# A change to a kernel

A Trainium2 kernel in raw Bass. Each change is traced through the code before it is run; then its result is given, and at the end why.

## The inputs

The reference program's inputs, by name, type and shape:

~~~text
x: float32 [6250, 256]
src: int32 [200000]
dst: int32 [200000]
L0_gnn_W: float32 [512, 256]
L0_gnn_b: float32 [256]
L0_mix_Wqkv: float32 [256, 768]
L0_mix_Wout: float32 [256, 256]
L0_mix_gamma: float32 [256]
L0_ffn_router_w: float32 [8, 256]
L0_ffn_w1: float32 [8, 256, 256]
L0_ffn_b1: float32 [8, 256]
L0_ffn_w2: float32 [8, 256, 256]
L0_ffn_b2: float32 [8, 256]
~~~

## The kernel

This version passes the check below. Parts that the changes do not touch are left out, as marked.

~~~python
from contextlib import ExitStack
import concourse.bass as bass
from concourse import mybir
F32 = mybir.dt.float32
F16 = mybir.dt.float16
I32 = mybir.dt.int32
U32 = mybir.dt.uint32
ALU = mybir.AluOpType
ACT = mybir.ActivationFunctionType
AX = mybir.AxisListType
P = 128
NODES = 6250
EDGES = 200000
D = 256
KC = D // P
HEADS = 8
DH = D // HEADS
EXPERTS = 8
LN_EPS = 1e-5
# ... lines 20 to 25 stand in the diff
EDGES_PER_NODE = EDGES // NODES
ZONE_TILES = 16
ZONE_NODES = ZONE_TILES * P // EDGES_PER_NODE
ZONE_BACK = (P - ZONE_NODES) // 2
TILES = BLOCKS * P * EDGES_PER_NODE // P
ZONES = TILES // ZONE_TILES
SUM_COLS = NODES_PAD + P
GROUP = 7
GROUPS = BLOCKS // GROUP
RING = 32
# ... lines 36 to 46 stand in the diff
TURN_PERIODS = 8
TURNS = 5
# ... lines 49 to 55 stand in the diff
C_MASK = 512
# ... lines 57 to 69 stand in the diff
TURN_STEPS = steps(TURN_PERIODS, TURN_TILES, TURN_TILES / (TURN_PERIODS * EXPERTS))
LAST_STEPS = steps(LAST_PERIODS, LAST_TILES, 3.5)[:-1]
def zones_ended(tiles):
# ... lines 73 to 79 stand in the diff
def b2_order():
    return [("zone", z) for k in range(B2_BLOCKS) for z in zones_ended(b2_tiles(k))]
def main_order(plan, heads):
    order = []
    for m, e, tiles in plan:
        if e == 0:
            order.append(("logits", m))
        if e == 2:
            order.append(("combine", m))
            if m in heads:
# ... lines 90 to 98 stand in the diff
class Uses:
    def __init__(self, base, order):
        self.base, self.at, self.count = base, {name: n for n, name in enumerate(order)}, len(order)
    def __getitem__(self, name):
        return self.base + self.at[name]
USES_B1 = len(b1_order())
USES_B2 = len(b2_order())
# ... lines 106 to 112 stand in the diff
HEAD0 = [("q", 0), ("context", 0), ("zone", 0), ("zone", 1), ("tokens", 0), ("logits", 0)]
BASE_MAIN = BASE_HEAD0 + len(HEAD0)
BASE_LAST = BASE_MAIN + TURNS * USES_TURN
LAST_ORDER = main_order(LAST_STEPS, range(LAST_PERIODS - 1))
class Block_:
    def __init__(self, number, half, parity):
        self.n, self.half, self.par = number, half, parity
# ... lines 120 to 122 left out
def gps_kernel(nc, x, src, dst, gnn_w, gnn_b, wqkv, wout, gamma, router_wt, w1, b1t, w2, b2, consts, out):
    with ExitStack() as ctx:
        def sb(name, cols, dt=F32, rows=P):
            return ctx.enter_context(nc.sbuf_tensor("sb_" + name, [rows, cols], dt))
        def bank(name):
            return ctx.enter_context(nc.psum_tensor("ps_" + name, [P, 512], F32))
        def sem(name):
            return ctx.enter_context(nc.semaphore(name))
        table = nc.dram_tensor("xn_table", [NODES_PAD, 2 * D], F16, kind="Internal").ap()
        xnt_dram = nc.dram_tensor("xn_transposed", [BLOCKS * P, D], F32, kind="Internal").ap()
        kv_dram = nc.dram_tensor("keys_values", [NODES_PAD, 2 * D], F32, kind="Internal").ap()
        zone_sum = [bank("zone0"), bank("zone1")]
        turned = bank("turned")
# ... lines 136 to 146 stand in the diff
        w_nb = sb("w_nb", KC * D)
        w_out = sb("w_out", KC * D)
        w_mix = sb("w_mix", KC * D)
        bias_row = sb("bias_row", D)
# ... lines 151 to 163 left out
        zone_deg = sb("zone_deg", ZONES + 3)
# ... lines 165 to 167 left out
        small = sb("small", 256)
        small_i = sb("small_i", 32, I32)
# ... lines 170 to 176 left out
        w_kv3 = w_kv[:, :].rearrange("p (k c) -> p k c", k=KC)
# ... lines 178 to 183 left out
        xn_all = arena[:, :].rearrange("p (b d) -> p b d", d=D)
        WE = EXPERTS * KC * D
# ... lines 186 to 189 left out
        def halves(ap):
            return ap.rearrange("p (k c) -> p k c", k=KC)
        def by_head(ap):
            return ap.rearrange("p (h c) -> p h c", h=HEADS)
        late = 2 * WE
        xnt = [buf(arena, n, late) for n in (0, 1)]
        x_in = [buf(arena, n, late) for n in (2, 3)]
        out_sb = [buf(arena, n, late) for n in (4, 5)]
        self_part, q_soft, gathered = (buf(arena, n, late) for n in (6, 7, 8))
        g_out, g_square, mixed, partly, x_mid = (buf(arena, n, late) for n in (9, 10, 11, 12, 13))
        tokens = buf(arena, 14, late)
# ... lines 201 to 207 left out
        xn_b = buf(stage, 0)
        xnt_b = [buf(stage, 1), buf(stage, 2)]
        kv_b = [stage[:, 3 * D:5 * D], stage[:, 5 * D:7 * D]]
        k_max = buf(stage, 7)
        k_max_row = buf(stage, 8)
        k_max_wide = buf(stage, 9)
        ctx_sb = buf(stage, 10)
        ctx_t = buf(stage, 11)
        k_b = [buf(arena, n, late) for n in range(4, 4 + KV_BUFS)]
        v_first = late + (4 + KV_BUFS) * D
        v_b = [arena[:, v_first + n * (D + KC):v_first + (n + 1) * (D + KC)].rearrange("p (k c) -> p k c", k=KC)
               for n in range(KV_BUFS)]
        mean_var = small[:, 42:56].rearrange("p (b c) -> p b c", c=2)
        var_eps = small[:, 56:63]
        half_v = small[:, 63:70]
        rstd7 = [small[:, 216:223], small[:, 223:230]]
        shift7 = [small[:, 230:237], small[:, 237:244]]
        far_max = small[:, 84:85]
        k_col = small[:, 85:87]
# ... lines 227 to 233 stand in the diff
        sq_var = small[:, 118:120]
        inv_norms = small[:, 120:122]
        h2 = small[:, 122:124]
        st6b = small[:, 124:130]
        mvb = small[:, 130:132]
        var_b = small[:, 132:133]
        inv_b = small[:, 133:134]
        h_b = small[:, 134:135]
# ... lines 242 to 273 left out
        zone_added = sem("zone_added")
        turn_filled, turn_read = sem("turn_filled"), sem("turn_read")
        pre_idx, pre_landed = sem("pre_idx"), sem("pre_landed")
# ... lines 277 to 283 stand in the diff
        k_chain = sem("k_chain")
        k_landed = [sem(f"k_landed{n}") for n in range(KV_BUFS)]
        k_shifted, k_exped, context_summed = sem("k_shifted"), sem("k_exped"), sem("context_summed")
# ... lines 287 to 291 left out
        sums_staged = sem("sums_staged")
# ... lines 293 to 297 left out
        hidden_act = sem("hidden_act")
        expert_filled = sem("expert_filled")
        expert_added = sem("expert_added")
# ... lines 301 to 307 stand in the diff
                sp.sem_inc(s, 16)
            x_rows = x.rearrange("(b p) d -> p b d", p=P)
            for g in range(GROUPS):
                sp.dma_start(xn_all[:, g * GROUP:(g + 1) * GROUP, :],
                             x_rows[:, g * GROUP:(g + 1) * GROUP, :]).then_inc(x_landed[g], 16)
                if g == 1:
                    sp.dma_start(far[:, :].bitcast(I32), dst).then_inc(dst_landed, 16)
            sp.dma_start(cst[:, :], consts).then_inc(const_landed, 16)
# ... lines 316 to 329 left out
            for g in range(GROUPS):
                sp.wait_ge(lo_made, g + 1)
                sp.dma_start(table_rows[:, g * GROUP:(g + 1) * GROUP, :],
                             rows16_of(g)).then_inc(rows_stored[g % 2], 16)
                if g == GROUPS // 2:
# ... lines 335 to 360 stand in the diff
                keys = kv_dram[bass.ds(b * P, rows), 0:D]
                values = kv_dram[bass.ds(b * P, rows), D:2 * D].rearrange("p (k c) -> p k c", k=KC)
                sp.dma_start(k_b[n][0:rows], keys).then_inc(k_landed[n], 16)
                sp.dma_start(v_b[n][0:rows, :, 0:P], values).then_inc(k_landed[n], 16)
            def load_block(b):
                sp.dma_start(xnt[b.par], xnt_dram[bass.ds(b.n * P, P), :]).then_inc(xnt_landed[b.par], 16)
                sp.dma_start(x_in[b.par], x[bass.ds(b.n * P, P), :]).then_inc(xin_landed[b.par], 16)
# ... lines 368 to 371 left out
            with sp.Fori(0, B2_TURNS - 1) as i:
                for k in range(B2_BLOCKS):
                    sp.wait_ge(context_summed, i * B2_BLOCKS + k + 1)
                    load_kv(i * B2_BLOCKS + k + KV_BUFS, k % KV_BUFS)
            for b in range(BLOCKS - 1 - B2_BLOCKS, BLOCKS - KV_BUFS):
                sp.wait_ge(context_summed, b + 1)
# ... lines 378 to 436 left out
        def _(pe):
# ... lines 438 to 440 left out
            def sum_tile(tile0, ring0, zone0, j):
                bank_ = zone_sum[(j // ZONE_TILES) % 2]
                oh = onehot3[:, j % OH_RING, :]
                rows = ring3[:, j % RING, :]
                first, last = j % ZONE_TILES == 0, j % ZONE_TILES == ZONE_TILES - 1
                if first:
                    pe.wait_ge(zone_copied, zone0 + j // ZONE_TILES + 1)
                pe.wait_ge(landed[j % RING], (ring0 + j // RING + 1) * 16)
                pe.wait_ge(onehot_made, tile0 + j + 1)
                pe.matmul(bank_[:, 0:D], oh, rows[:, 0:D], start=first, stop=False, skip_group_check=True)
                pe.matmul(bank_[:, 0:D + 1], oh, rows[:, D:2 * D + 1], start=False, stop=last,
                          skip_group_check=True).then_inc(tiles_used, 1)
            def turn(use, ins, width):
                pe.wait_ge(turn_read, use)
                for k in range(KC):
                    t = pe.transpose(turned[:, k * P:(k + 1) * P], ins[:, k * P:(k + 1) * P], eye)
                return t
# ... lines 458 to 464 left out
            with pe.If(some_far > 0):
                with pe.Fori(0, ZONES) as z:
                    pe.wait_ge(pre_landed, (z + 1) * (16 * ZONE_TILES))
                    stand_alone(pe, passed)
                    with pe.Fori(0, BLOCKS) as w:
                        n = z * BLOCKS + w
                        pe.wait_ge(pre_onehots, n + 1)
                        for j in range(ZONE_TILES):
# ... lines 473 to 475 left out
                            mm = pe.matmul(zone_sum[0][:, 0:D + 1], oh, rows[:, D:2 * D + 1], start=False,
                                           stop=j == ZONE_TILES - 1, skip_group_check=True)
                        mm.then_inc(pre_summed, 1)
                        pe.wait_ge(pre_copied, n + 1)
                        pe.wait_ge(pre_added, n + 1)
                        for k in range(KC):
                            t = pe.transpose(turned[:, k * P:(k + 1) * P], zone_sb[0][:, k * P:(k + 1) * P], eye)
# ... lines 483 to 506 stand in the diff
            turn(USE_KMAX_ROW, k_max_wide, D).then_inc(turn_filled, 1)
            pe.wait_ge(turn_read, USE_KMAX_ROW + 1)
            for c in range(KC):
                pe.matmul(expert[c][:, 0:P + 1], zeros[:, 0:P], zeros[:, :], start=True, stop=False,
                          skip_group_check=True)
            def add_context(b, n, rows=P, stop=False):
                pe.wait_ge(k_exped, b + 1)
                for c in range(KC):
                    mm = pe.matmul(expert[c][:, 0:P + 1], k_b[n][0:rows, c * P:(c + 1) * P],
                                   v_b[n][0:rows, c, :], start=False, stop=stop, skip_group_check=True)
# ... lines 517 to 526 stand in the diff
            def project(b):
                pe.wait_ge(xnt_landed[b.par], b.half * 16 + 16)
                if not b.first:
                    pe.wait_ge(proj_read, 2 * b.n)
                for c in range(KC):
                    mm = pe.matmul(proj[:, :], halves(xnt[b.par])[:, c, :], w_aq3[:, c, :],
                                   start=c == 0, stop=c == KC - 1)
                mm.then_inc(proj_filled, 1)
            def turn_q(b, use):
                pe.wait_ge(q_ready, b.n + 1)
                pe.wait_ge(sums_staged, b.n + 1)
# ... lines 538 to 544 stand in the diff
                pe.wait_ge(turn_read, use + 1)
                pe.wait_ge(proj_read, 2 * b.n + 1)
                for c in range(KC):
                    pe.matmul(proj[:, 0:D], halves(gathered)[:, c, :], w_nb3[:, c, :],
                              start=c == 0, stop=c == KC - 1, skip_group_check=True)
                for c in range(KC):
                    mm = pe.matmul(proj[:, D:2 * D], halves(q_turned[:, 0:D])[:, c, :], w_mix3[:, c, :],
                                   start=c == 0, stop=c == KC - 1, skip_group_check=True)
                mm.then_inc(proj_filled, 1)
            def turn_tokens(b, use):
                pe.wait_ge(tokens_ready, b.n + 1)
                turn(use, tokens, D).then_inc(turn_filled, 1)
            def route(b, use):
                pe.wait_ge(turn_read, use)
                for c in range(KC):
                    mm = pe.matmul(turned[:, 0:EXPERTS], halves(tokens_t[b.par])[:, c, :], router3[:, c, :],
# ... lines 561 to 570 left out
            def up(b, e):
                pe.wait_ge(hidden_act, b.n * EXPERTS + e + 1)
                for j in range(KC):
                    for c in range(KC):
                        mm = pe.matmul(hidden[e % 2][:, j * P:(j + 1) * P],
# ... lines 576 to 578 left out
            def down(n, e):
                pe.wait_ge(hidden_act, n + 3)
                pe.wait_ge(expert_added, n + 1)
                for c in range(KC):
                    mm = pe.matmul(expert[e % 2][:, 0:D], halves(act_h[e % 2])[:, c, :], w2_sb[:, e, c, :],
                                   start=c == 0, stop=c == KC - 1, skip_group_check=True)
                mm.then_inc(expert_filled, 1)
            def step(b, nxt, m, e, tiles, uses, tile0, ring0, zone0):
                for j in tiles:
                    sum_tile(tile0, ring0, zone0, j)
                if e == 0:
                    pe.wait_ge(turn_read, uses["logits", m])
# ... lines 591 to 597 left out
                up(b, e)
                if nxt:
                    if e == 0:
# ... lines 601 to 612 stand in the diff
                for j in HEAD0_PARTS[n]:
                    sum_tile(HEAD0_TILE, HEAD0_TILE // RING, HEAD0_TILE // ZONE_TILES, j)
            project(b0)
# ... lines 616 to 619 left out
            turn(uses0["context", 0], ctx_sb, D).then_inc(turn_filled, 1)
            sum_part(1)
            pe.wait_ge(turn_read, uses0["context", 0] + 1)
            pe.wait_ge(proj_read, 1)
            for c in range(KC):
                mm = pe.matmul(proj[:, c * D:(c + 1) * D], halves(ctx_t)[:, c, :], w_out3[:, c, :],
                               start=True, stop=True, skip_group_check=True)
            mm.then_inc(mix_filled, 1)
# ... lines 628 to 635 left out
            with pe.Fori(0, TURNS) as s:
                uses = Uses(s * USES_TURN + BASE_MAIN, main_order(TURN_STEPS, range(TURN_PERIODS + 1)))
                for m, e, tiles in TURN_STEPS:
                    b, nxt = (block_at(s * TURN_PERIODS, s * (TURN_PERIODS // 2), n) for n in (m, m + 1))
# ... lines 640 to 642 left out
            first, tile0 = TURNS * TURN_PERIODS, TILES - LAST_TILES
            for m, e, tiles in LAST_STEPS:
                b, nxt = (block_at(first, first // 2, n) for n in (m, m + 1))
                step(b, nxt if nxt.n < BLOCKS else None, m, e, tiles, Uses(BASE_LAST, LAST_ORDER), tile0,
                     tile0 // RING, tile0 // ZONE_TILES)
            down(BLOCKS * EXPERTS - 1, EXPERTS - 1)
        @block.scalar
# ... lines 650 to 655 stand in the diff
                    xb = xn_all[:, g * GROUP + b, :]
                    ins = act.activation(xb, xb, ACT.Identity, bias=shift7[g % 2][:, b:b + 1],
                                         scale=rstd7[g % 2][:, b:b + 1])
                ins.then_inc(xn_made, 1)
# ... lines 660 to 662 left out
                act.activation(rows16_of(g)[:, :, 0:D], xn_all[:, g * GROUP:(g + 1) * GROUP, :],
                               ACT.Copy).then_inc(hi_made, 1)
            act.wait_ge(flag_made, 1)
            some_far = act.value_load(flag[0:1, 0:1], min_val=0, max_val=P * NODES_PAD)
            with act.If(some_far > 0):
                with act.Fori(0, ZONES * BLOCKS) as n:
                    act.wait_ge(pre_summed, n + 2)
                    act.wait_ge(pre_added, n + 1)
                    act.activation(zone_sb[0][:, :], zone_sum[0][:, 0:D + 1], ACT.Copy).then_inc(pre_copied, 1)
                act.wait_ge(pre_added, ZONES * BLOCKS + 1)
            def copy_zone(tile0, zone0, z):
                act.wait_ge(tiles_used, tile0 + (z + 1) * ZONE_TILES + RING)
                act.wait_ge(zone_added, zone0 + z + 1)
                act.activation(zone_sb[z % 2][:, :], zone_sum[z % 2][:, 0:D + 1],
# ... lines 677 to 697 stand in the diff
            with act.Fori(0, B2_TURNS) as i:
# ... lines 699 to 705 stand in the diff
                act.activation(q_soft, q_soft, ACT.Exp).then_inc(q_exped, 1)
            def copy_q(b, use):
                act.wait_ge(turn_filled, use + 1)
                act.activation(q_turned, turned[:, 0:D + 1], ACT.Copy).then_inc(turn_read, 1)
            def copy_tokens(b, use):
                act.wait_ge(turn_filled, use + 1)
                act.activation(tokens_t[b.par], turned[:, 0:D], ACT.Copy).then_inc(turn_read, 1)
            def gelu(b, e):
                act.wait_ge(hidden_filled, b.n * EXPERTS + e + 1)
                act.wait_ge(expert_filled, b.n * EXPERTS + e + 1)
                for j in range(KC):
                    ins = act.activation(halves(act_h[e % 2])[:, j, :], hidden[e % 2][:, j * P:(j + 1) * P],
                                         ACT.Gelu, bias=b1_col[:, e * KC + j:e * KC + j + 1])
                ins.then_inc(hidden_act, 1)
# ... lines 720 to 744 left out
            with act.Fori(0, TURNS) as s:
                uses = Uses(s * USES_TURN + BASE_MAIN, main_order(TURN_STEPS, range(TURN_PERIODS + 1)))
                for m, e, tiles in TURN_STEPS:
                    b, nxt = (block_at(s * TURN_PERIODS, s * (TURN_PERIODS // 2), n) for n in (m, m + 1))
                    step(b, nxt, m, e, tiles, uses, s * TURN_TILES + MAIN_TILE,
                         s * (TURN_TILES // ZONE_TILES) + MAIN_TILE // ZONE_TILES)
            first, tile0 = TURNS * TURN_PERIODS, TILES - LAST_TILES
            for m, e, tiles in LAST_STEPS:
                b, nxt = (block_at(first, first // 2, n) for n in (m, m + 1))
# ... lines 754 to 756 left out
        def _(dve):
            dve.sem_inc(zone_added, 2)
            dve.sem_inc(expert_added, 2)
            dve.sem_inc(pre_added, 1)
            class Chain:
                def __init__(self, done, before, links=0):
                    self.done, self.before, self.links = done, before, links
                def link(self, ins, meanwhile=None):
                    self.links += 1
                    ins.then_inc(self.done, 1)
                    if meanwhile:
                        next(meanwhile, None)
                    dve.wait_ge(self.done, self.before + self.links)
            def rsqrt(chain, v, y, h, bits, meanwhile=None):
                chain.link(dve.tensor_scalar(bits, v.bitcast(I32), 1, None, ALU.logical_shift_right), meanwhile)
                chain.link(dve.tensor_scalar(y.bitcast(I32), bits, -1.0, float(RSQRT_MAGIC), ALU.mult, ALU.add),
                           meanwhile)
                for _ in range(3):
                    chain.link(dve.tensor_tensor(h, v, y, ALU.mult), meanwhile)
                    chain.link(dve.scalar_tensor_tensor(out=h, in0=h, scalar=-0.5, in1=y, op0=ALU.mult,
# ... lines 777 to 782 stand in the diff
            dve.memset(far_deg[:, :], 0.0)
            def take_stats(g):
                dve.wait_ge(x_landed[g], 16)
                for b in range(GROUP):
                    ins = dve.bn_stats(stats[g % 2][:, 6 * b:6 * b + 6], xn_all[:, g * GROUP + b, :])
                    if b == GROUP - 1:
                        ins.then_inc(stats_made, 1)
                    yield
            below, outside = (ring[:, :].bitcast(F32)[:, n * TILES:(n + 1) * TILES] for n in (0, 1))
            def place_edges():
# ... lines 793 to 795 left out
                dve.tensor_tensor(rel[:, :], dst_i, rel[:, :].bitcast(I32), ALU.subtract).then_inc(far_chain, 1)
# ... lines 797 to 820 left out
            for g in range(GROUPS):
# ... lines 822 to 827 left out
                for b in range(GROUP):
                    ins = dve.bn_aggr(mean_var[:, b, :], stats[g % 2][:, 6 * b:6 * b + 6])
# ... lines 830 to 832 left out
                dve.scalar_tensor_tensor(out=shift7[g % 2], in0=mean_var[:, :, 0], scalar=-1.0, in1=rstd7[g % 2],
                                         op0=ALU.mult, op1=ALU.mult).then_inc(rstd_made, 1)
                for _ in meanwhile:
                    pass
# ... lines 837 to 842 stand in the diff
            dve.wait_ge(turn_filled, USE_FLAG + 1)
            dve.tensor_copy(small[0:1, 244:245], turned[0:1, 0:1]).then_inc(turn_read, 1)
            dve.wait_ge(turn_read, USE_FLAG + 1)
            dve.tensor_copy(flag[0:1, 0:1], small[0:1, 244:245]).then_inc(flag_made, 1)
# ... lines 847 to 852 left out
            with dve.If(some_far > 0):
                with dve.Fori(0, ZONES) as z:
                    dve.tensor_scalar(far_now[:, :], far[:, bass.ds(z * ZONE_TILES, ZONE_TILES)], -1.0, None,
                                      ALU.add).then_inc(pre_chain, 1)
                    with dve.Fori(0, BLOCKS) as w:
# ... lines 858 to 860 left out
                        for j in range(ZONE_TILES):
                            ins = make_onehot(j, far_now[:, j:j + 1])
# ... lines 863 to 876 left out
            def add_zone(uses, zone0, z, zone_expr):
                dve.wait_ge(turn_filled, uses["zone", z] + 1)
                dve.wait_ge(zone_added, zone0 + z + 2)
                window = sums3[:, :, bass.ds(zone_expr * ZONE_NODES, P)]
                dve.tensor_tensor(window, turned3, window, ALU.add).then_inc(turn_read, 1)
                dve.tensor_copy(zone_deg[:, bass.ds(zone_expr + 1, 1)],
                                zone_sb[z % 2][:, D:D + 1]).then_inc(zone_added, 1)
            def copy_rel(tile0, tiles, copies):
                dve.wait_ge(onehot_made, tile0 + LEAD)
                dve.tensor_copy(rel_now[:, 0:tiles], rel[:, bass.ds(tile0 + LEAD, tiles)]).then_inc(rel_copied, 1)
                dve.wait_ge(rel_copied, copies)
            for t in range(LEAD):
                tile_onehot(t, rel[:, t:t + 1], t)
# ... lines 890 to 906 stand in the diff
                ins = dve.memset(v_b[n][:, :, P:P + 1], 1.0)
            chain.link(ins)
            dve.wait_ge(turn_filled, USE_KMAX_COL + 1)
            dve.tensor_reduce(k_col, turned3, AX.X, ALU.max).then_inc(turn_read, 1)
            dve.wait_ge(turn_read, USE_KMAX_COL + 1)
# ... lines 912 to 914 left out
            dve.wait_ge(turn_filled, USE_KMAX_ROW + 1)
            dve.tensor_copy(k_max_row, turned[:, 0:D]).then_inc(turn_read, 1)
            dve.wait_ge(turn_read, USE_KMAX_ROW + 1)
            def shift_keys(b, uses_before, n, rows=P):
                dve.wait_ge(k_landed[n], uses_before * 32 + 32)
                dve.tensor_tensor(k_b[n][0:rows], k_b[n][0:rows], k_max_row[0:rows],
# ... lines 921 to 928 stand in the diff
                        tile_onehot(tile0 + j + LEAD, rel_now[:, j:j + 1], (j + LEAD) % OH_RING)
                    for z in zones_ended(b2_tiles(k)):
                        add_zone(uses, zone0, z, zone0 + z)
# ... lines 932 to 942 left out
            def soften_q(b):
# ... lines 944 to 947 left out
                dve.tensor_tensor(by_head(q_soft), by_head(q_soft),
                                  q_sum.unsqueeze(2).to_broadcast([P, HEADS, DH]), ALU.mult).then_inc(q_ready, 1)
            def stage_sums(b):
                dve.wait_ge(zone_added, ZONES + 2 if isinstance(b.n, int) and b.n == BLOCKS - 1 else b.n * 2 + 5)
# ... lines 952 to 958 stand in the diff
                chain.link(dve.tensor_tensor(inv_deg, q_turned[:, D:D + 1], far_deg[:, bass.ds(b.n, 1)], ALU.add),
                           meanwhile)
                chain.link(dve.tensor_scalar(inv_deg, inv_deg, 1.0, None, ALU.max), meanwhile)
                chain.link(dve.reciprocal(inv_deg, inv_deg), meanwhile)
                return chain
            def take_parts(b, chain, meanwhile=None):
# ... lines 965 to 970 left out
                dve.scalar_tensor_tensor(out=mixed, in0=proj[:, D:2 * D], scalar=mv[:, 0:1], in1=gamma_row[:, :],
                                         op0=ALU.subtract, op1=ALU.mult).then_inc(proj_read, 1)
                chain.link(dve.tensor_scalar(g_out, g_out, 0.0, None, ALU.max), meanwhile)
                chain.link(dve.tensor_tensor_reduce(g_square, g_out, g_out, 1.0, 0.0, ALU.mult, ALU.add,
# ... lines 975 to 983 stand in the diff
                chain.link(dve.scalar_tensor_tensor(out=x_mid, in0=mixed, scalar=inv_norms[:, 1:2], in1=partly,
                                                    op0=ALU.mult, op1=ALU.add), meanwhile)
            def make_tokens(b, chain, meanwhile=None):
                chain.link(dve.bn_stats(st6b, x_mid), meanwhile)
# ... lines 988 to 998 stand in the diff
                dve.wait_ge(turn_filled, use + 1)
                dve.tensor_copy(logits, turned[:, 0:EXPERTS]).then_inc(turn_read, 1)
                dve.wait_ge(turn_read, use + 1)
# ... lines 1002 to 1040 left out
            def step(b, nxt, m, e, tiles, uses, tile0, zone0, heads):
# ... lines 1042 to 1048 left out
                if nxt:
# ... lines 1050 to 1054 left out
                    if e == 3:
                        heads[m] = invert_degrees(nxt, uses["q", m + 1], meanwhile)
                        take_parts(nxt, heads[m], meanwhile)
                    if e == 4:
# ... lines 1059 to 1064 stand in the diff
                    add_expert(b.n * EXPERTS + e - 1, (e - 1) % EXPERTS, b.par if e > 0 else 1 - b.par)
                for z in zones_ended(tiles):
                    add_zone(uses, zone0, z, zone0 + z)
# ... lines 1068 to 1074 stand in the diff
                pass
            soften_q(b0)
            stage_sums(b0)
            meanwhile = onehots(HEAD0_PARTS[1], tile0)
            chain = k_links
            dve.wait_ge(context_summed, BLOCKS)
            for c in range(KC):
                ins = dve.reciprocal(ctx_scale[:, c:c + 1], expert[c][:, P:P + 1])
            chain.link(ins, meanwhile)
            chain.link(dve.tensor_scalar(ctx_scale, ctx_scale, SCALE, None, ALU.mult), meanwhile)
            for c in range(KC):
                ins = dve.scalar_tensor_tensor(out=halves(ctx_sb)[:, c, :], in0=expert[c][:, 0:P],
# ... lines 1087 to 1089 left out
            dve.wait_ge(turn_filled, uses0["context", 0] + 1)
            dve.tensor_copy(ctx_t, turned[:, 0:D]).then_inc(turn_read, 1)
# ... lines 1092 to 1094 left out
            dve.tensor_copy(w_mix[:, :], proj[:, :]).then_inc(mix_ready, 1)
# ... lines 1096 to 1098 left out
            chain = invert_degrees(b0, uses0["q", 0], meanwhile)
            take_parts(b0, chain, meanwhile)
            join_parts(b0, chain, meanwhile)
            for _ in meanwhile:
# ... lines 1103 to 1120 stand in the diff
                     tile0 // ZONE_TILES, heads)
            add_expert(BLOCKS * EXPERTS - 1, EXPERTS - 1, (BLOCKS - 1) % 2)
def constants():
    import numpy as np
# ... lines 1125 to 1163 left out
~~~

## The check

Each version is built for the chip and then run in the instruction-level simulator with its race detector on. The run must end, and the outputs must be finite and agree with the reference within bounds. A version can fail by a data race, a semaphore race, a deadlock, NaN or inf, wrong values, a read of memory that it has not written, or a refusal by the build. The simulator fills memory that was never written with NaN and refuses most reads of bytes that still belong to an earlier tile. The race detector takes semaphore waits and drains, with what follows from them, as order. Queue order serves between TensorE's matmuls and transposes, except in the row-tile case below; on another engine it does not order a compute instruction's write after an earlier compute instruction's read, whatever the distance. It also counts as data races, when nothing orders them, two engines on one PSUM bank and 32-partition quadrant, reads included; two matmuls from different row tiles of one tiling mode into one bank and quadrant; and two Pool instructions in which different Q7 cores both read or both write the same 16 partitions, the cores being counted from each operand's start partition. A wait on an engine's compute instruction covers its earlier compute instructions. Most reads of SBUF or PSUM bytes last written under another tensor's name are refused, padding included.

## Change 1, to the kernel above

~~~diff
--- before.py
+++ after.py
@@ -20,6 +20,7 @@
 NORM_FLOOR = 1e-12
 SCALE = DH ** -0.5
 RSQRT_MAGIC = 0x5F3759DF
+RSQRT_UNSCALE = -1.0 / 8192
 BLOCKS = -(-NODES // P)
 LAST_ROWS = NODES - (BLOCKS - 1) * P
 NODES_PAD = BLOCKS * P
@@ -36,11 +37,12 @@
 OH_RING = 16
 GATHERS_PER_WAIT = 8
 LEAD = 8
+B1_BLOCKS, B1_TURNS = 12, 4
 B1_TILES = 2 * ZONE_TILES
-B2_BLOCKS, B2_TURNS = 24, 2
+B2_BLOCKS, B2_TURNS = 16, 3
 B2_TILES = 2 * ZONE_TILES
-KV_BUFS = 6
-HEAD0_TILE = GROUPS * B1_TILES + B2_TURNS * B2_TILES
+KV_BUFS = 4
+HEAD0_TILE = B1_TURNS * B1_TILES + B2_TURNS * B2_TILES
 HEAD0_PARTS = (range(0, 8), range(8, 16), range(16, 2 * ZONE_TILES))
 MAIN_TILE = HEAD0_TILE + 2 * ZONE_TILES
 TURN_TILES = 14 * ZONE_TILES
@@ -49,7 +51,8 @@
 LAST_PERIODS = BLOCKS - TURNS * TURN_PERIODS
 LAST_TILES = TILES - MAIN_TILE - TURNS * TURN_TILES
 IDX_CHUNK = TURN_TILES // 4
-assert BLOCKS == GROUP * GROUPS == B2_BLOCKS * B2_TURNS + 1 and B2_BLOCKS % KV_BUFS == 0
+assert BLOCKS == GROUP * GROUPS == B1_BLOCKS * B1_TURNS + 1 == B2_BLOCKS * B2_TURNS + 1
+assert B1_BLOCKS % 2 == 0 and B2_BLOCKS % KV_BUFS == 0
 assert TILES % TURN_TILES == 0 and MAIN_TILE % RING == 0
 C_EYE = P
 C_IOTA = 384
@@ -57,13 +60,14 @@
 C_COLS = 640
 WEIGHT_LOADS = 10
 Q_LINKS, SPLIT_LINKS = 3, 1
-HEAD_LINKS = 37
+HEAD_LINKS = 32
 ROUTE_LINKS, PICK_LINKS = 9, 7
 def b1_tiles(k):
-    return range(k * B1_TILES // GROUP, (k + 1) * B1_TILES // GROUP)
+    return range(k * B1_TILES // B1_BLOCKS, (k + 1) * B1_TILES // B1_BLOCKS)
 def b2_tiles(k):
-    extra = B2_TILES - B2_BLOCKS
-    return range(extra + k if k else 0, extra + k + 1)
+    extra = 8
+    count = [0] + [extra + (B2_TILES - extra) * n // B2_BLOCKS for n in range(1, B2_BLOCKS + 1)]
+    return range(count[k], count[k + 1])
 def steps(periods, tiles, rate):
     count = [min(tiles, int(rate * k)) for k in range(periods * EXPERTS)] + [tiles]
     return [(*divmod(k + 1, EXPERTS), range(count[k], count[k + 1])) for k in range(periods * EXPERTS)]
@@ -73,7 +77,7 @@
     return [j // ZONE_TILES for j in tiles if j % ZONE_TILES == ZONE_TILES - 1]
 def b1_order():
     order = []
-    for k in range(GROUP):
+    for k in range(B1_BLOCKS):
         order.append(("xn", k))
         order += [("zone", z) for z in zones_ended(b1_tiles(k))]
     return order
@@ -90,9 +94,9 @@
                 order.append(("q", m + 1))
         if e == 3:
             order.append(("bias", m))
+        order += [("zone", z) for z in zones_ended(tiles)]
         if e == EXPERTS - 1 and m in heads:
             order.append(("tokens", m + 1))
-        order += [("zone", z) for z in zones_ended(tiles)]
     return order
 def stand_alone(engine, passed):
     engine.sem_inc(passed, 1)
@@ -106,7 +110,7 @@
 USES_TURN = len(main_order(TURN_STEPS, range(TURN_PERIODS)))
 USE_FLAG = 0
 BASE_B1 = 1
-USE_KMAX_COL = BASE_B1 + GROUPS * USES_B1
+USE_KMAX_COL = BASE_B1 + B1_TURNS * USES_B1 + 1
 USE_KMAX_ROW = USE_KMAX_COL + 1
 BASE_B2 = USE_KMAX_COL + 2
 BASE_HEAD0 = BASE_B2 + B2_TURNS * USES_B2
@@ -136,11 +140,14 @@
         proj = bank("proj")
         hidden = [bank("hidden0"), bank("hidden1")]
         expert = [bank("expert0"), bank("expert1")]
+        kv_bank = [proj, hidden[0]]
         cst = sb("consts", C_COLS)
         eye = cst[:, C_EYE:C_EYE + P]
         head_mask = cst[:, C_MASK:C_MASK + P]
         iota_e = cst[:, C_IOTA:C_IOTA + EXPERTS]
         iota16 = sb("iota16", P, F16)
+        shifted16 = sb("shifted16", 3 * P, F16)
+        deg4 = sb("deg4", 4, F16)
         ones = sb("ones", P)
         w_kv = sb("w_kv", KC * 2 * D)
         w_aq = sb("w_aq", KC * 2 * D)
@@ -227,7 +234,6 @@
         ctx_scale = small[:, 87:89]
         q_max = small[:, 89:97]
         q_sum = small[:, 97:105]
-        deg4 = small[:, 105:109]
         inv_deg = small[:, 109:110]
         st6 = small[:, 110:116]
         mv = small[:, 116:118]
@@ -277,7 +283,8 @@
         pre_chain, pre_onehots, pre_summed = sem("pre_chain"), sem("pre_onehots"), sem("pre_summed")
         pre_copied, pre_turned, pre_added = sem("pre_copied"), sem("pre_turned"), sem("pre_added")
         xn_copied = sem("xn_copied")
-        kv_filled, kv_copied = sem("kv_filled"), sem("kv_copied")
+        kv_filled = sem("kv_filled")
+        kv_copied = sem("kv_copied")
         xnt_stored = [sem("xnt_stored0"), sem("xnt_stored1")]
         kv_stored = [sem("kv_stored0"), sem("kv_stored1")]
         k_maxed = sem("k_maxed")
@@ -301,7 +308,7 @@
         out_stored = [sem("out_stored0"), sem("out_stored1")]
         block = ctx.enter_context(nc.Block())
         def kv_uses(i, k):
-            return (4 * i if k % 2 == 0 else 3 * i) + k // 2
+            return i * (B1_BLOCKS // 2) + k // 2
         @block.sync
         def _(sp):
             for s in out_stored + kv_stored + xnt_stored:
@@ -335,26 +342,26 @@
                     sp.dma_start(idx[:, :], src).then_inc(idx_landed, 16)
                     for to, of in loads:
                         sp.dma_start(to, of).then_inc(weights_landed, 16)
+            def store_block(b, k, use):
+                sp.wait_ge(turn_read, use + 1)
+                sp.dma_start(xnt_dram[bass.ds(b * P, P), :], xnt_b[k % 2]).then_inc(xnt_stored[k % 2], 16)
+                sp.wait_ge(kv_copied, b + 3)
+                sp.dma_start(kv_dram[bass.ds(b * P, P), :], kv_b[k % 2]).then_inc(kv_stored[k % 2], 16)
             def store_turn(i):
                 uses = Uses(i * USES_B1 + BASE_B1, b1_order())
-                for k in range(GROUP):
-                    sp.wait_ge(turn_read, uses["xn", k] + 1)
-                    sp.dma_start(xnt_dram[bass.ds((i * GROUP + k) * P, P), :],
-                                 xnt_b[k % 2]).then_inc(xnt_stored[k % 2], 16)
-                    sp.wait_ge(kv_copied, i * GROUP + k + 1)
-                    sp.dma_start(kv_dram[bass.ds((i * GROUP + k) * P, P), :],
-                                 kv_b[k % 2]).then_inc(kv_stored[k % 2], 16)
-            turns_w1, turns_w2 = (-(-n * EXPERTS * KC // GROUP) for n in (1, 2))
+                for k in range(B1_BLOCKS):
+                    store_block(i * B1_BLOCKS + k, k, uses["xn", k])
+            turns_w1, turns_w2 = (-(-n * EXPERTS * KC // B1_BLOCKS) for n in (1, 2))
             with sp.Fori(0, turns_w1) as i:
                 store_turn(i)
             sp.dma_start(w1_sb, w1.rearrange("e (k p) h -> p e k h", p=P)).then_inc(experts_landed, 16)
             with sp.Fori(turns_w1, turns_w2) as i:
                 store_turn(i)
             sp.dma_start(w2_sb, w2.rearrange("e (k p) h -> p e k h", p=P)).then_inc(experts_landed, 16)
-            with sp.Fori(turns_w2, GROUPS) as i:
+            with sp.Fori(turns_w2, B1_TURNS) as i:
                 store_turn(i)
-            sp.wait_ge(turn_read, BASE_B1 + GROUPS * USES_B1)
-            for n, uses_n in ((0, 4 * GROUPS), (1, 3 * GROUPS)):
+            store_block(BLOCKS - 1, 0, BASE_B1 + B1_TURNS * USES_B1)
+            for n, uses_n in ((0, BLOCKS // 2 + 1), (1, BLOCKS // 2)):
                 sp.wait_ge(kv_stored[n], 16 + 16 * uses_n)
                 sp.wait_ge(xnt_stored[n], 16 + 16 * uses_n)
             def load_kv(b, n, rows=P):
@@ -483,24 +490,27 @@
                         t.then_inc(pre_turned, 1)
                 pe.wait_ge(pre_added, ZONES * BLOCKS + 1)
             pe.wait_ge(weights_landed, 16 * WEIGHT_LOADS)
-            with pe.Fori(0, GROUPS) as i:
+            def transpose_xn(b, use):
+                pe.wait_ge(xn_copied, b + 1)
+                turn(use, xn_b, D).then_inc(turn_filled, 1)
+            def keys_values(b, k, use):
+                pe.wait_ge(turn_read, use + 1)
+                pe.wait_ge(kv_copied, b + 1)
+                for c in range(KC):
+                    mm = pe.matmul(kv_bank[k % 2][:, :], halves(xnt_b[k % 2])[:, c, :], w_kv3[:, c, :],
+                                   start=c == 0, stop=c == KC - 1)
+                mm.then_inc(kv_filled, 1)
+            with pe.Fori(0, B1_TURNS) as i:
                 uses = Uses(i * USES_B1 + BASE_B1, b1_order())
-                for k in range(GROUP):
-                    pe.wait_ge(xn_copied, i * GROUP + k + 1)
-                    turn(uses["xn", k], xn_b, D).then_inc(turn_filled, 1)
+                for k in range(B1_BLOCKS):
+                    transpose_xn(i * B1_BLOCKS + k, uses["xn", k])
                     for j in b1_tiles(k):
                         sum_tile(i * B1_TILES, i, i * 2, j)
-                    pe.wait_ge(turn_read, uses["xn", k] + 1)
-                    if k > 0:
-                        pe.wait_ge(kv_copied, i * GROUP + k)
-                    for c in range(KC):
-                        mm = pe.matmul(proj[:, :], halves(xnt_b[k % 2])[:, c, :], w_kv3[:, c, :],
-                                       start=c == 0, stop=c == KC - 1)
-                    mm.then_inc(kv_filled, 1)
+                    keys_values(i * B1_BLOCKS + k, k, uses["xn", k])
                     for z in zones_ended(b1_tiles(k)):
                         turn_zone(uses, i * 2, z)
-                    if k == GROUP - 1:
-                        pe.wait_ge(kv_copied, i * GROUP + k + 1)
+            transpose_xn(BLOCKS - 1, BASE_B1 + B1_TURNS * USES_B1)
+            keys_values(BLOCKS - 1, 0, BASE_B1 + B1_TURNS * USES_B1)
             pe.wait_ge(k_maxed, BLOCKS + 1)
             turn(USE_KMAX_COL, k_max, D).then_inc(turn_filled, 1)
             pe.wait_ge(k_chain, 3)
@@ -517,10 +527,10 @@
                 mm.then_inc(context_summed, 1)
             with pe.Fori(0, B2_TURNS) as i:
                 uses = Uses(i * USES_B2 + BASE_B2, b2_order())
-                tile0, zone0 = i * B2_TILES + GROUPS * B1_TILES, i * 2 + 2 * GROUPS
+                tile0, zone0 = i * B2_TILES + B1_TURNS * B1_TILES, i * 2 + 2 * B1_TURNS
                 for k in range(B2_BLOCKS):
                     for j in b2_tiles(k):
-                        sum_tile(tile0, i + GROUPS, zone0, j)
+                        sum_tile(tile0, i + B1_TURNS, zone0, j)
                     add_context(i * B2_BLOCKS + k, k % KV_BUFS)
                     for z in zones_ended(b2_tiles(k)):
                         turn_zone(uses, zone0, z)
@@ -538,7 +548,7 @@
                 turn(use, q_soft, D)
                 for n in range(4):
                     move = (n - 1) * ZONE_NODES - ZONE_BACK
-                    mm = pe.matmul(turned[:, D:D + 1], cst[:, P - move:2 * P - move], deg4[:, n:n + 1],
+                    mm = pe.matmul(turned[:, D:D + 1], shifted16[:, P - move:2 * P - move], deg4[:, n:n + 1],
                                    start=n == 0, stop=n == 3, skip_group_check=True)
                 mm.then_inc(turn_filled, 1)
             def mix(b, use):
@@ -601,12 +611,12 @@
                         project(nxt)
                     if e == 2:
                         turn_q(nxt, uses["q", m + 1])
-                    if e == EXPERTS - 1:
-                        turn_tokens(nxt, uses["tokens", m + 1])
                 if e > 0 or not b.first:
                     down(b.n * EXPERTS + e - 1, (e - 1) % EXPERTS)
                 for z in zones_ended(tiles):
                     turn_zone(uses, zone0, z)
+                if e == EXPERTS - 1 and nxt:
+                    turn_tokens(nxt, uses["tokens", m + 1])
             b0, b1 = Block_(0, 0, 0), Block_(1, 0, 1)
             uses0 = Uses(BASE_HEAD0, HEAD0)
             def sum_part(n):
@@ -650,6 +660,7 @@
         def _(act):
             act.sem_inc(zone_copied, 2)
             act.sem_inc(hidden_act, 2)
+            act.sem_inc(kv_copied, 2)
             for g in range(GROUPS):
                 act.wait_ge(rstd_made, g + 1)
                 for b in range(GROUP):
@@ -677,21 +688,31 @@
                                ACT.Copy).then_inc(zone_copied, 1)
             for n in (0, 1):
                 act.wait_ge(rows_stored[n], 16 * ((GROUPS + 1 - n) // 2))
-            with act.Fori(0, GROUPS) as i:
+            def copy_xn(b, before):
+                act.wait_ge(turn_filled, before)
+                act.activation(xn_b, xn_all[:, bass.ds(b, 1), :].rearrange("p b d -> p (b d)"),
+                               ACT.Copy).then_inc(xn_copied, 1)
+            def copy_xnt(i, k, use):
+                act.wait_ge(turn_filled, use + 1)
+                act.wait_ge(xnt_stored[k % 2], kv_uses(i, k) * 16 + 16)
+                act.activation(xnt_b[k % 2], turned[:, 0:D], ACT.Copy).then_inc(turn_read, 1)
+            def copy_kv(i, k):
+                b = i * B1_BLOCKS + k
+                act.wait_ge(kv_filled, b + 1)
+                act.wait_ge(kv_stored[k % 2], kv_uses(i, k) * 16 + 16)
+                act.wait_ge(k_maxed, b + 1)
+                act.activation(kv_b[k % 2], kv_bank[k % 2][:, :], ACT.Copy).then_inc(kv_copied, 1)
+            with act.Fori(0, B1_TURNS) as i:
                 uses = Uses(i * USES_B1 + BASE_B1, b1_order())
-                for k in range(GROUP):
-                    act.wait_ge(turn_filled, uses["xn", k - 1] + 1 if k else i * USES_B1 + BASE_B1)
-                    act.activation(xn_b, xn_all[:, bass.ds(i * GROUP + k, 1), :].rearrange("p b d -> p (b d)"),
-                                   ACT.Copy).then_inc(xn_copied, 1)
-                    act.wait_ge(turn_filled, uses["xn", k] + 1)
-                    act.wait_ge(xnt_stored[k % 2], kv_uses(i, k) * 16 + 16)
-                    act.activation(xnt_b[k % 2], turned[:, 0:D], ACT.Copy).then_inc(turn_read, 1)
+                for k in range(B1_BLOCKS):
+                    copy_xn(i * B1_BLOCKS + k, uses["xn", k - 1] + 1 if k else i * USES_B1 + BASE_B1)
+                    copy_xnt(i, k, uses["xn", k])
                     for z in zones_ended(b1_tiles(k)):
                         copy_zone(i * B1_TILES, i * 2, z)
-                    act.wait_ge(kv_filled, i * GROUP + k + 1)
-                    act.wait_ge(kv_stored[k % 2], kv_uses(i, k) * 16 + 16)
-                    act.wait_ge(k_maxed, i * GROUP + k + 1)
-                    act.activation(kv_b[k % 2], proj[:, :], ACT.Copy).then_inc(kv_copied, 1)
+                    copy_kv(i, k)
+            copy_xn(BLOCKS - 1, BASE_B1 + B1_TURNS * USES_B1)
+            copy_xnt(B1_TURNS, 0, BASE_B1 + B1_TURNS * USES_B1)
+            copy_kv(B1_TURNS, 0)
             def exp_keys(b, n, rows=P):
                 act.wait_ge(k_shifted, b + 1)
                 act.activation(k_b[n][0:rows], k_b[n][0:rows], ACT.Exp).then_inc(k_exped, 1)
@@ -699,7 +720,7 @@
                 for k in range(B2_BLOCKS):
                     exp_keys(i * B2_BLOCKS + k, k % KV_BUFS)
                     for z in zones_ended(b2_tiles(k)):
-                        copy_zone(i * B2_TILES + GROUPS * B1_TILES, i * 2 + 2 * GROUPS, z)
+                        copy_zone(i * B2_TILES + B1_TURNS * B1_TILES, i * 2 + 2 * B1_TURNS, z)
             exp_keys(BLOCKS - 1, 0, LAST_ROWS)
             def exp_q(b):
                 act.wait_ge(proj_read, 2 * b.n + 1)
@@ -777,6 +798,20 @@
                                                         op1=ALU.mult), meanwhile)
                     chain.link(dve.scalar_tensor_tensor(out=y, in0=h, scalar=1.5, in1=y, op0=ALU.add,
                                                         op1=ALU.mult), meanwhile)
+            def rsqrt_scaled(chain, v, z, h, bits, meanwhile=None):
+                chain.link(dve.tensor_scalar(bits, v.bitcast(I32), 1, None, ALU.logical_shift_right), meanwhile)
+                chain.link(dve.tensor_scalar(z.bitcast(I32), bits, -1.0, float(RSQRT_MAGIC), ALU.mult, ALU.add),
+                           meanwhile)
+                cols = [slice(n, n + 1) for n in range(v.shape[1])]
+                for three in (3.0, 3.0 * 2 ** 2, 3.0 * 16 ** 2):
+                    for n in cols:
+                        ins = dve.scalar_tensor_tensor(out=h[:, n], in0=z[:, n], scalar=v[:, n], in1=z[:, n],
+                                                       op0=ALU.mult, op1=ALU.mult)
+                    chain.link(ins, meanwhile)
+                    for n in cols:
+                        ins = dve.scalar_tensor_tensor(out=z[:, n], in0=h[:, n], scalar=-three, in1=z[:, n],
+                                                       op0=ALU.add, op1=ALU.mult)
+                    chain.link(ins, meanwhile)
             dve.memset(ones[:, :], 1.0)
             dve.memset(zeros[:, :], 0.0)
             dve.memset(zone_deg[:, :], 0.0)
@@ -837,6 +872,7 @@
             for _ in edges:
                 pass
             dve.wait_ge(const_landed, 16)
+            dve.tensor_copy(shifted16[:, :], cst[:, 0:3 * P])
             dve.tensor_copy(iota16[:, :], cst[:, C_IOTA:C_IOTA + P]).then_inc(far_chain, 1)
             dve.wait_ge(far_reduced, 1)
             dve.memset(ring3[:, :, 2 * D:2 * D + 1], 1.0).then_inc(cleared, 1)
@@ -890,17 +926,20 @@
             for n in (0, 1):
                 dve.wait_ge(rows_stored[n], 16 * ((GROUPS + 1 - n) // 2))
             dve.memset(k_max, -3.0e38).then_inc(k_maxed, 1)
-            with dve.Fori(0, GROUPS) as i:
+            def max_keys(b, k):
+                dve.wait_ge(kv_copied, b + 3)
+                dve.wait_ge(k_maxed, b + 1)
+                dve.tensor_tensor(k_max, k_max, kv_b[k % 2][:, 0:D], ALU.max).then_inc(k_maxed, 1)
+            with dve.Fori(0, B1_TURNS) as i:
                 uses = Uses(i * USES_B1 + BASE_B1, b1_order())
                 copy_rel(i * B1_TILES, B1_TILES, i + 1)
-                for k in range(GROUP):
+                for k in range(B1_BLOCKS):
                     for j in b1_tiles(k):
                         tile_onehot(i * B1_TILES + j + LEAD, rel_now[:, j:j + 1], (j + LEAD) % OH_RING)
-                    dve.wait_ge(kv_copied, i * GROUP + k + 1)
-                    dve.wait_ge(k_maxed, i * GROUP + k + 1)
-                    dve.tensor_tensor(k_max, k_max, kv_b[k % 2][:, 0:D], ALU.max).then_inc(k_maxed, 1)
+                    max_keys(i * B1_BLOCKS + k, k)
                     for z in zones_ended(b1_tiles(k)):
                         add_zone(uses, i * 2, z, i * 2 + z)
+            max_keys(BLOCKS - 1, 0)
             chain = Chain(k_chain, 0)
             dve.wait_ge(xn_copied, BLOCKS)
             for n in range(KV_BUFS):
@@ -921,8 +960,8 @@
                                   ALU.subtract).then_inc(k_shifted, 1)
             with dve.Fori(0, B2_TURNS) as i:
                 uses = Uses(i * USES_B2 + BASE_B2, b2_order())
-                tile0, zone0 = i * B2_TILES + GROUPS * B1_TILES, i * 2 + 2 * GROUPS
-                copy_rel(tile0, B2_TILES, i + GROUPS + 1)
+                tile0, zone0 = i * B2_TILES + B1_TURNS * B1_TILES, i * 2 + 2 * B1_TURNS
+                copy_rel(tile0, B2_TILES, i + B1_TURNS + 1)
                 for k in range(B2_BLOCKS):
                     shift_keys(i * B2_BLOCKS + k, i * (B2_BLOCKS // KV_BUFS) + k // KV_BUFS, k % KV_BUFS)
                     for j in b2_tiles(k):
@@ -952,7 +991,7 @@
                 if not b.first:
                     dve.wait_ge(proj_filled, b.n * 2)
                 dve.tensor_copy(halves(gathered), sums3[:, :, bass.ds(b.n * P + ZONE_BACK, P)])
-                dve.tensor_copy(deg4, zone_deg[:, bass.ds(b.n * 2, 4)]).then_inc(sums_staged, 1)
+                dve.tensor_copy(deg4[:, :], zone_deg[:, bass.ds(b.n * 2, 4)]).then_inc(sums_staged, 1)
             def invert_degrees(b, use, meanwhile=None):
                 chain = Chain(head_chain, b.n * HEAD_LINKS)
                 dve.wait_ge(turn_read, use + 1)
@@ -975,9 +1014,10 @@
                                                     sq_var[:, 0:1]), meanwhile)
                 chain.link(dve.tensor_scalar(sq_var[:, 1:2], mv[:, 1:2], LN_EPS, None, ALU.add), meanwhile)
             def join_parts(b, chain, meanwhile=None):
-                rsqrt(chain, sq_var, inv_norms, h2, small_i[:, 24:26], meanwhile)
-                chain.link(dve.tensor_scalar(inv_norms[:, 0:1], inv_norms[:, 0:1], 1.0 / NORM_FLOOR, None, ALU.min),
-                           meanwhile)
+                rsqrt_scaled(chain, sq_var, inv_norms, h2, small_i[:, 24:26], meanwhile)
+                dve.tensor_scalar(inv_norms[:, 1:2], inv_norms[:, 1:2], RSQRT_UNSCALE, None, ALU.mult)
+                chain.link(dve.tensor_scalar(inv_norms[:, 0:1], inv_norms[:, 0:1], RSQRT_UNSCALE, 1.0 / NORM_FLOOR,
+                                             ALU.mult, ALU.min), meanwhile)
                 dve.wait_ge(xin_landed[b.par], b.half * 16 + 16)
                 chain.link(dve.scalar_tensor_tensor(out=partly, in0=g_out, scalar=inv_norms[:, 0:1],
                                                     in1=x_in[b.par], op0=ALU.mult, op1=ALU.add), meanwhile)
@@ -988,11 +1028,13 @@
                 stand_alone(dve, passed)
                 chain.link(dve.bn_aggr(mvb, st6b), meanwhile)
                 chain.link(dve.tensor_scalar(var_b, mvb[:, 1:2], LN_EPS, None, ALU.add), meanwhile)
-                rsqrt(chain, var_b, inv_b, h_b, small_i[:, 26:27], meanwhile)
+                rsqrt_scaled(chain, var_b, inv_b, h_b, small_i[:, 26:27], meanwhile)
+                chain.link(dve.tensor_scalar(inv_b, inv_b, RSQRT_UNSCALE, None, ALU.mult), meanwhile)
                 dve.tensor_scalar(tokens, x_mid, mvb[:, 0:1], inv_b, ALU.subtract, ALU.mult).then_inc(tokens_ready, 1)
+            def start_output(b, chain):
                 dve.wait_ge(tokens_ready, b.n + 1)
                 dve.wait_ge(out_stored[b.par], b.half * 16 + 16)
-                chain.link(dve.tensor_tensor(out_sb[b.par], x_mid, tokens, ALU.add), meanwhile)
+                chain.link(dve.tensor_tensor(out_sb[b.par], x_mid, tokens, ALU.add))
                 assert chain.links == HEAD_LINKS
             def pick(b, use, meanwhile):
                 chain = Chain(route_chain, b.n * ROUTE_LINKS)
@@ -1059,6 +1101,8 @@
                         join_parts(nxt, heads[m], meanwhile)
                     if e == 5:
                         make_tokens(nxt, heads[m], meanwhile)
+                    if e == 6:
+                        start_output(nxt, heads[m])
                 for _ in meanwhile:
                     pass
                 if e > 0 or not b.first:
@@ -1068,7 +1112,7 @@
             b0, b1 = Block_(0, 0, 0), Block_(1, 0, 1)
             uses0 = Uses(BASE_HEAD0, HEAD0)
             tile0, zone0 = HEAD0_TILE, HEAD0_TILE // ZONE_TILES
-            copy_rel(tile0, MAIN_TILE - HEAD0_TILE, GROUPS + B2_TURNS + 1)
+            copy_rel(tile0, MAIN_TILE - HEAD0_TILE, B1_TURNS + B2_TURNS + 1)
             split_projection(b0)
             meanwhile = onehots(HEAD0_PARTS[0], tile0)
             for _ in meanwhile:
@@ -1103,18 +1147,19 @@
                 pass
             add_zone(uses0, zone0, 1, zone0 + 1)
             make_tokens(b0, chain)
+            start_output(b0, chain)
             heads = {}
             step(b0, b1, 0, 0, range(0), uses0, 0, 0, heads)
             with dve.Fori(0, TURNS) as s:
                 uses = Uses(s * USES_TURN + BASE_MAIN, main_order(TURN_STEPS, range(TURN_PERIODS + 1)))
                 tile0 = s * TURN_TILES + MAIN_TILE
                 zone0 = s * (TURN_TILES // ZONE_TILES) + MAIN_TILE // ZONE_TILES
-                copy_rel(tile0, TURN_TILES, s + GROUPS + B2_TURNS + 2)
+                copy_rel(tile0, TURN_TILES, s + B1_TURNS + B2_TURNS + 2)
                 for m, e, tiles in TURN_STEPS:
                     b, nxt = (block_at(s * TURN_PERIODS, s * (TURN_PERIODS // 2), n) for n in (m, m + 1))
                     step(b, nxt, m, e, tiles, uses, tile0, zone0, heads)
             first, tile0 = TURNS * TURN_PERIODS, TILES - LAST_TILES
-            copy_rel(tile0, LAST_TILES - LEAD, GROUPS + B2_TURNS + TURNS + 2)
+            copy_rel(tile0, LAST_TILES - LEAD, B1_TURNS + B2_TURNS + TURNS + 2)
             for m, e, tiles in LAST_STEPS:
                 b, nxt = (block_at(first, first // 2, n) for n in (m, m + 1))
                 step(b, nxt if nxt.n < BLOCKS else None, m, e, tiles, Uses(BASE_LAST, LAST_ORDER), tile0,
~~~

### Trace

1. Hunks in order.
- Constants: `RSQRT_UNSCALE`; `B1_BLOCKS, B1_TURNS = 12, 4`; B2 becomes 16 x 3; `KV_BUFS` 4; `HEAD0_TILE` and, through it, `MAIN_TILE` and `LAST_TILES`.
- `HEAD_LINKS` 32; new `b1_tiles` and `b2_tiles`; zones move ahead of "tokens" in `main_order`; `USE_KMAX_COL` plus 1.
- `kv_bank = [proj, hidden[0]]`; new SBUF `shifted16` and `deg4`, both fp16.
- SP: `store_block` and turn splits. PE: `transpose_xn`, `keys_values`, `turn_q` operands, `turn_tokens` after the zones. ACT: `copy_xn`, `copy_xnt`, `copy_kv`, and `sem_inc(kv_copied, 2)`.
- DVE: `rsqrt_scaled`, `max_keys`, `start_output` split from `make_tokens`.

2. Sizes. BLOCKS = 49, TILES = 49*128*32/128 = 1568, ZONES = 98, ZONE_NODES = 64. HEAD0_TILE = 4*32 + 3*32 = 224 (was 288). MAIN_TILE = 256 (was 320). LAST_TILES = 1568 - 256 - 5*224 = 192 (was 128). The asserts hold: 49 = 12*4+1 = 16*3+1, 16 % 4 = 0, 256 % 32 = 0. So 64 tiles, four zones, move from the early phases into the last one.

3. B1 double bank. Can `keys_values(b)` overwrite an unread bank? It waits `kv_copied >= b + 1`; the semaphore starts at 2, so copies 0 to b-2 are done, and block b-2 was the last user of that bank. Block 0 meets 1 and block 48 meets 49. `max_keys` and `store_block` wait `b + 3`, which means copy b is done. `copy_kv` waits `k_maxed >= b + 1` (max of b-1 done, b-2 included) and `kv_stored` at `kv_uses*16 + 16`: block 2 needs 32, the initial 16 plus the store of block 0. Block 48 uses i=4, k=0: 24 earlier uses, 400. This closes.

4. B1 uses. USES_B1 = 12 + 2 = 14; block 48 takes index 1 + 56 = 57, and `USE_KMAX_COL` = 58 follows it. On SP, turns_w1 = ceil(16/12) = 2 and turns_w2 = ceil(32/12) = 3, so 24 and 36 blocks are stored before the 16 and 32 blocks under w1 and w2 are overwritten. Closed.

5. B2. count = 0, 9, 11, 12, ..., 32. Tile 15 falls in k=5 (count[5]=15, count[6]=17) and tile 31 in k=15. `KV_BUFS` 4 divides 16, so slot indices repeat per turn, and `shift_keys` counts i*4 + k//4 earlier uses.

6. rsqrt. With z0 = y, the factors are (h-3)z = -2y1, then (4vy1^2-12)(-2y1) = 16y2, then -8192y3; RSQRT_UNSCALE = -1/8192 undoes it. The links are 8 per call instead of 11: 37 - 6 + 1 for the new `inv_b` link = 32, which agrees with `HEAD_LINKS`. The unlinked multiply on `inv_norms[:, 1:2]` is followed by a linked one, whose wait covers the earlier instruction before `x_mid` reads it.

7. fp16 operands. `move` is -96, -32, 32, 96, so the slices span 32 to 352 of the 384 columns copied from `cst[:, 0:3 * P]`. `deg4` is written by `stage_sums` before `sums_staged`, on which `turn_q` waits. Both operands of that matmul are now fp16.

8. Token order. `main_order` puts zones before "tokens", and PE calls `turn_zone` before `turn_tokens`, so the two lists agree. In `make_tokens` and `start_output` the second still waits `tokens_ready`.

9. Does the later zone schedule feed `stage_sums` in time? It waits `zone_added >= b.n * 2 + 5`. The semaphore starts at 2 and grows by 1 per zone (`add_zone` of zone Z waits Z + 2 and leaves Z + 3), so block n needs 2n + 3 zones, numbers 0 to 2n + 2. `turn_q(nxt, ...)` runs on PE at e == 2 and waits `sums_staged >= b.n + 1`. In the printed `step` it stands before `for z in zones_ended(tiles): turn_zone(...)`, so only zones of earlier steps can help.

10. Steps give (m, e) = divmod(k + 1, 8); at e == 2, k = 8m + 1, and count[k] = int(3.5*(8m+1)) = 28m + 3 tiles belong to earlier steps. Main turn s = 4 begins with 16 + 56 = 72 zones; nxt is block 33 + m and needs 69 + 2m. m=0: 72 against 69. m=5: 143 tiles, 8 zones, 80 against 79. m=7: 199 tiles, 12 zones, 84 against 83. The main turns hold, with one zone to spare.

11. The last phase begins with 16 + 70 = 86 zones; tile0 = 1568 - 192 = 1376, zone0 = 86, and nxt is block 41 + m, needing 85 + 2m. m=0: 86 against 85. m=1: 31 tiles, 1 zone, 87 against 87. m=2: 59, 3, 89 against 89. m=3: 87, 5, 91 against 91. m=4: 115, 7, 93 against 93. m=5: 143 tiles, 8 zones, 94 against 95. One short.

12. Could the missing zone come another way? Block 46 needs `zone_added >= 97`, so zone 94, which is z = 8, whose last tile is j = 143. count[41] = 143 and count[42] = 147, so tile 143 belongs to step m=5, e=2 itself. PE sums it at the step's start, but its `turn_zone` follows `turn_q`. `turn_q` for block 46 waits `sums_staged >= 47`; DVE gives that only after `zone_added >= 97`; `add_zone` for zone 94 first waits `turn_filled` at `uses["zone", 8] + 1`, which PE issues only after `turn_q`. `main_order` also lists ("q", 6) before that zone.

13. The DVE lines that place `stage_sums` in `step` are left out, but they do not matter: wherever DVE calls it, PE's `turn_q` waits for it ahead of the `turn_zone` that it needs. Only block 48 has the special bound `ZONES + 2`. In the old version the last phase began with 90 zones and all 128 tiles were summed by k = 37, so m=5 had 98 against 95 and never blocked. The cycle is therefore new.

14. Block 47 (m=6) would be short too: 171 tiles, 10 zones, 96 against 97.

15. Weighing. The B1 banks, the fp16 operands, the rsqrt scaling and the link counts close. The circular wait among PE `turn_q`, DVE `stage_sums` and PE `turn_zone` for block 46 holds on every schedule, since it rests on program order and counts alone. No earlier fault was found in the printed lines. The forecast is a deadlock in the last phase.

Verdict before the run: it deadlocks (chance of passing: 4 in 100).

### Result

The version failed with a data race.

~~~text
RaceCondition: Single-core race (core 0)
WRITE(sb_arena) without proper synchronization with prior op READ(sb_arena) which is PE instruction #778, but this WRITE is only synchronized with PE instructions through #777.
Prior Instruction I-2743 :  PE Matmult wait:S[k_exped]>=49 out=[dt.float32@ps_expert0_set:[[512, 128], [1, 129]]] in=[dt.float32@sb_arena_set+10240:[[12544, 106], [1, 129]], dt.float32@sb_arena_set+9216:[[12544, 106], [1, 128]]] start_tensor_calc=False stop_tensor_calc=True tile_size=(128, 128) tile_position=(0, 0) 
Current Instruction I-9946 : DVE TensorCopy wait:S[zone_added]>=5 out=[dt.float32@sb_arena_set+10240:[[12544, 128], [1, 256]]] in=[dt.float32@sb_sums_set+32:[[12800, 128], [6400, 2], [1, 128]]] 
~~~

## Trying a fix

The trace missed this race. PE #778 reads rows 0 to 105 of `v_b[0]` at column 10240 for block 48; the DVE copy waits only `zone_added>=5` and writes `gathered` there in `stage_sums(b0)`. `late` is 8192 and `gathered` is buffer 8, 8192 + 2048 = 10240. `KV_BUFS` 4 moves `v_first` from buffer 14... to 8192 + 8*256 = 10240; with 6 it was 10752, and `gathered` lay on `k_b[4]`, free of block 48. The order reaches #777, likely `project(b0)`. A repair is the `context_summed` wait before that copy; moving the later one suffices, as other overlaps follow it or involve earlier blocks. Step 11's deadlock also remains: by `turn_q`, m=5 and m=6 need 144 and 176 tiles, against 143 and 171. Rate 4 gives 164 and 192.

~~~diff
--- before.py
+++ after.py
@@ -73,5 +73,5 @@
     return [(*divmod(k + 1, EXPERTS), range(count[k], count[k + 1])) for k in range(periods * EXPERTS)]
 TURN_STEPS = steps(TURN_PERIODS, TURN_TILES, TURN_TILES / (TURN_PERIODS * EXPERTS))
-LAST_STEPS = steps(LAST_PERIODS, LAST_TILES, 3.5)[:-1]
+LAST_STEPS = steps(LAST_PERIODS, LAST_TILES, 4)[:-1]
 def zones_ended(tiles):
     return [j // ZONE_TILES for j in tiles if j % ZONE_TILES == ZONE_TILES - 1]
@@ -1119,8 +1119,8 @@
                 pass
             soften_q(b0)
+            dve.wait_ge(context_summed, BLOCKS)
             stage_sums(b0)
             meanwhile = onehots(HEAD0_PARTS[1], tile0)
             chain = k_links
-            dve.wait_ge(context_summed, BLOCKS)
             for c in range(KC):
                 ins = dve.reciprocal(ctx_scale[:, c:c + 1], expert[c][:, P:P + 1])
~~~

The 49th `context_summed` increment covers both matmuls of block 48. They cannot stand behind `turn_q`, which needs the very copy that came after #778, so the moved wait closes no cycle. At rate 4 all 192 tiles end by k=47, zones end at e=0 or e=4 as some main steps already do, and every last-phase block has its zones. Left-out step code in the last phase is the remaining risk. Chance of passing: 83 in 100.

The patched version passed the check.

The run confirms that the two hunks pass together; neither was tested alone, and the patched version was not run on a chip. The moved wait cures the race and gives up the overlap of staging block 0 with adding block 48. "from buffer 14..." is false: with `KV_BUFS` 6, `v_first` began at buffer 10. "likely `project(b0)`" guesses at left-out lines. That the other overlaps need no further wait rests partly on left-out lines; the passing run reported no race in them.

## Why change 1 failed

Two names for the same bytes of the arena need the later writer ordered behind the last reader of the earlier contents. That rule comes from the check and the code; the Trainium skill's page "Trainium Architecture — The Big Picture" also calls unsynchronised concurrent access to the same memory a real hazard. The count of zones waited for here, `zone_added>=5`, says nothing of the context matmuls.

Before the change, the `k_b[4]` under `gathered` was last used by block 46, likely already covered by the projection wait, and `v_b[0]` began under `g_square`, written after the `context_summed` wait. On a chip the copy could overwrite values not yet read (not run).

The trace in hindsight. Step 5 stopped short: "`KV_BUFS` 4 divides 16, so slot indices repeat per turn" is true, but the step checked only slot numbers and not whether the buffers stayed clear of their neighbours in the arena. Step 1 listed `KV_BUFS` 4 without its unchanged dependents. The printed `v_first` line and the order of `stage_sums(b0)` and the `context_summed` wait pointed to the race, though the PE line that adds block 48 is not printed.

Step 15's "No earlier fault was found in the printed lines" therefore missed one that lies in the head, long before the last phase, and its forecast of a deadlock is not what ended the run.

The deadlock of steps 9 to 14 survives a recount (94 zones against 95 for block 46, 96 against 97 for block 47), but no run reached it. The patched version lacks it: at rate 4, m=5 has 10 zones, 96 against 95, and m=6 has 12 zones, 98 against 97.

To carry over. When a count or size that sets offsets in a shared arena changes, recompute every offset derived from it, and for each newly overlapping pair check that the later writer is ordered behind every earlier access to the old contents, by its own wait or through other waits.
